# A change to a kernel

A Trainium2 kernel in raw Bass. Each change is traced through the code before it is run; then its result is given, and at the end why.

## The inputs

From the reference program:

~~~python
kernel_name = 'mk_conv_preact_d2_conv_nchw64_2e1203'
~~~

The reference program's inputs, by name, type and shape:

~~~text
x: float32 [8, 64, 256, 256]
L0_conv_weights1: float32 [64, 64, 32, 32]
L0_conv_weights2: float32 [64, 64, 32, 32]
L1_conv_Wq: float32 [64, 64]
L1_conv_bq: float32 [64]
L1_conv_Wk: float32 [64, 64]
L1_conv_bk: float32 [64]
L1_conv_Wv: float32 [64, 64]
L1_conv_bv: float32 [64]
L1_conv_Wo: float32 [8, 64]
L1_conv_bo: float32 [8]
~~~

## The kernel

This version passes the check below. Parts that the changes do not touch are left out, as marked.

~~~python
from contextlib import ExitStack
import concourse.bass as bass
import numpy as np
from concourse import mybir
F32 = mybir.dt.float32
I32 = mybir.dt.int32
U32 = mybir.dt.uint32
ALU = mybir.AluOpType
ACT = mybir.ActivationFunctionType
AX = mybir.AxisListType
P = 128
B, C, H, W = 8, 64, 256, 256
MODES = 32
KH = 2 * MODES
R = 4
GP = 512
J = GP // P
GROUPS = H * W // GP
GROUP_BITS = GROUPS.bit_length() - 1
NG = J * R
SEG = GROUPS // 4
TURN = 8
RX = 8
RR = 4
RP = 4
EPS = 1e-5
KV = 2 * C
QO = C + 2 * R
LAST = TURN - 1
HELPED = NG - 2
EARLY = J - 1
SPREAD = TURN - 1
PIECES = 4
C_DR = 0
C_DC = C_DR + 2 * KH
C_DH = C_DC + 2 * MODES
C_DW = C_DH + 2 * P
C_ID = C_DW + W
C_GX = C_ID + P
C_GY = C_GX + NG
C_GM = C_GY + GROUPS + TURN
C_END = C_GM + P
# ... lines 43 to 61 left out
    px = J * p[:, None] + np.arange(J)[None, :]
# ... lines 63 to 69 left out
def batches(eng, body):
    body(0, 0)
    with eng.Fori(0, (B - 2) // 2) as i:
        body(2 * i + 1, 1)
        body(2 * i + 2, 0)
    body(B - 1, 1)
def slots(eng, body, first=False, last=False, count=SEG):
    turns = count // TURN
    lo, hi = (1 if first else 0), (turns - 1 if last else turns)
    if first:
        for u in range(TURN):
            body(u, u)
    with eng.Fori(lo, hi) as t:
        for u in range(TURN):
            body(TURN * t + u, u)
    if last:
        for u in range(TURN):
            body(TURN * (turns - 1) + u, u)
def uses(s, u, ring):
    return (s - u) // TURN * (TURN // ring) + u // ring + 1
def buffer_of(u):
    return RR if u == LAST else u % RR
# ... lines 92 to 100 left out
def reached(s, lag):
    return not isinstance(s, int) or s >= lag
def value(eng, v):
    return v if isinstance(v, int) else eng.to_reg(v)
def at_least(eng, sem, value):
    if isinstance(value, int) and value <= 0:
        return
    eng.wait_ge(sem, value)
def spectral_conv_and_sampled_attention(nc, x, w1, w2, Wq, bq, Wk, bk, Wv, bv, Wo, bo, consts, out):
    ctx = ExitStack()
    with ctx:
        def sb(name, shape, dt=F32):
            return ctx.enter_context(nc.sbuf_tensor(name, shape, dt))
        def sem(name):
            return ctx.enter_context(nc.semaphore(name))
        def sems(name, n):
            return [sem(f"{name}{i}") for i in range(n)]
        x1 = nc.dram_tensor("x1", (B * GROUPS, C, GP), F32, kind="Internal").ap()
        tab = [nc.dram_tensor(f"kv_rows{i}", (H * W, KV), F32, kind="Internal").ap() for i in range(2)]
        x_planes = x.rearrange("b c (p j) w -> (b c) p (j w)", j=2)
        out_v = out.rearrange("b c (s g) w -> b c s (g w)", s=GROUPS)
        w_modes = [w.rearrange("i o x y -> i o (x y)") for w in (w1, w2)]
        tab_v = [t.rearrange("(g p j) c -> g p (j c)", p=P, j=J) for t in tab]
# ... lines 124 to 128 left out
        ident = cst[:, C_ID:C_GX]
# ... lines 130 to 133 left out
        wb = sb("wb", [C + 1, 3, C + 1])
        wob = sb("wob", [2 * R, C + 1])
        woT = sb("woT", [C + 1, 2 * R])
        waug = sb("waug", [C + 1, KV + QO])
        norm = sb("norm", [C + 1, C + 1])
        wkv = sb("wkv", [C + 1, KV])
        wqo = sb("wqo", [C + 1, 2, QO])
        xg = sb("xg", [C + 1, RX, GP])
        qs = sb("qs", [P, RR, J * C])
        idx = sb("idx", [P, RR, NG], U32)
        pos = sb("pos", [P, 2, NG])
        posi = sb("posi", [P, 2, NG], I32)
        posr = sb("posr", [P, 2, NG])
        above = sb("above", [P, 2, NG])
        rows = sb("rows", [P, RR + 1, NG, KV])
        xe = sb("xe", [C + 1, GP])
        pose = sb("pose", [P, 2, 2])
        posei = sb("posei", [P, 2, 2], I32)
        poser = sb("poser", [P, 2, 2])
        abovee = sb("abovee", [P, 2, 2])
        idxe = sb("idxe", [P, 2])
        idxt = sb("idxt", [2, P], I32)
        prod = sb("prod", [P, NG, C])
        pv = prod
        ysum = sb("ysum", [P, J, C])
        score = sb("score", [P, NG])
        xa = sb("xa", [P, RP, 2, GP])
        T1 = sb("T1", [P, 2, KH, C])
# ... lines 162 to 166 left out
        x1o = sb("x1o", [P, 2, 2, GP])
        xd = sb("xd", [C + 1, 2, 4, GP])
        V = xd[0:MODES, :, :, :].rearrange("m a g f -> m (a g f)").rearrange("m (o h k) -> m o h k", o=C, h=2)
        kvs = sb("kvs", [P, 2, 4, J * KV])
        Us = kvs[:, 0, 0:2, 0:W]
        bn = sb("bn", [P, C, 6])
        bnv = bn[:, :, :].rearrange("p c (e k) -> p c e k", e=2)
        msq = sb("msq", [P, C, 2])
# ... lines 175 to 184 left out
        def bank(name):
            return ctx.enter_context(nc.psum_tensor(name, [P, 512], F32))
        ps_qo = [bank("ps_qo0"), bank("ps_qo1")]
        ps_y = bank("ps_y")
        ps_m = bank("ps_m")
        off_early = ps_qo[0][:, J * QO:J * QO + 2 * R]
        idx_early = ps_qo[1][0:2, J * QO:J * QO + P]
        ps_a = bank("ps_a")
        ps_b = [bank(f"ps_b{i}") for i in range(3)]
        PM_SUM, PM_GS, PM_MB, PM_W = 0, 4, 64, 128
        q = ps_a[:, 0:J * C]
        attn = ps_a[:, J * C:J * C + NG]
        consts_loaded = sem("consts_loaded")
        weights_loaded = sem("weights_loaded")
        memsets_done = sem("memsets_done")
# ... lines 200 to 203 left out
        q_copied = sem("q_copied")
# ... lines 205 to 214 left out
        score_ready = sem("score_ready")
        attn_ready = sem("attn_ready")
        q_staged = sem("q_staged")
        pv_done = sem("pv_done")
        y_summed = sem("y_summed")
        y_ready = sem("y_ready")
        out_ready = sem("out_ready")
# ... lines 222 to 240 left out
        x1_written = sem("x1_written")
        x1_stored = sems("x1_stored", 2)
        xd_loaded = sems("xd_loaded", 2)
        kv_ready = sem("kv_ready")
        kv_copied = sem("kv_copied")
        kv_stored = sems("kv_stored", 2)
        mean_raw = sem("mean_raw")
        stat_step = sem("stat_step")
        sums_ready = sem("sums_ready")
# ... lines 250 to 252 left out
        wn_ready = sem("wn_ready")
        wkvqo_ready = sem("wkvqo_ready")
        STAT_STEPS = 11
        def lead(eng):
            eng.wait_ge(consts_loaded, 16)
        def table_complete(eng, b):
            stored = value(eng, 16 * (SEG // 2) * (b + 1))
            lead(eng)
            for k in range(2):
                eng.wait_ge(kv_stored[k], stored)
        def take_rows(eng, engine, which, landed, G, u, par, piece=0, pieces=1):
            if u == 0:
                return
# ... lines 266 to 273 left out
                skip_runtime_bounds_check_because="the positions are clamped to the image")
            for k, pixel in enumerate(picked):
                p = a + k
                eng.dma_start(rows[p:p + 1, RR, HELPED + which, :], tab[par][bass.ds(pixel, 1), :]).then_inc(landed, 16)
        block = ctx.enter_context(nc.Block())
        @block.sync
        def _(sp):
# ... lines 281 to 294 left out
            def load_mixing(n, s, u):
                if u % 2 == 0:
                    at_least(sp, mixed, SEG * n + s - 2)
                    for half in range(2):
                        sp.dma_start(wm[C * half:C * (half + 1), u // 2 % 2, :, :],
                                     w_modes[half][:, :, bass.ds(MODES * s, 2 * MODES)]).then_inc(wm_loaded[u // 2 % 2], 16)
            def load_groups(n, s, u):
                at_least(sp, kv_ready, GROUPS * n + 4 * s - 4)
                sp.dma_start(xd[0:C, u % 2, :, :], x1[bass.ds(GROUPS * n + 4 * s, 4), :, :].rearrange("g c f -> c g f")
                             ).then_inc(xd_loaded[u % 2], 16)
            def x1_complete(n):
                for k in range(2):
# ... lines 307 to 365 left out
                def slot_d(s, u):
                    store_and_load(G0 + 3 * SEG + s, u)
                    if isinstance(s, int) and s == 0:
                        x1_complete(n)
                    load_groups(n, s, u)
                    help_gather(G0 + 3 * SEG + s, u)
# ... lines 372 to 381 left out
        def _(pool):
            def gather(G, u, par):
                ready, used = value(pool, G + 1), value(pool, G - RR + 1)
                lead(pool)
                pool.wait_ge(idx_ready, ready)
                at_least(pool, pv_done, used)
                v = buffer_of(u)
                for k in range(HELPED if u == LAST else NG):
                    nc.gpsimd.indirect_dma_start(
                        out=rows[:, v, k, :], out_offset=None, in_=tab[par],
                        in_offset=bass.IndirectOffsetOnAxis(ap=idx[:, u % RR, k:k + 1], axis=0),
                    ).then_inc(gathered[v][k * 2 // NG], 16)
            def batch(b, par):
                table_complete(pool, b)
                slots(pool, lambda s, u: gather(GROUPS * b + s, u, par),
                      first=isinstance(b, int) and b == 0, count=GROUPS)
            batches(pool, batch)
        @block.tensor
        def _(pe):
            mm_ = nc.tensor.matmul
            pe.wait_ge(consts_loaded, 16)
            def rowdct(n, s, u):
                k = SEG * n + s
                at_least(pe, t1_written, k - 1)
                at_least(pe, kv_copied, GROUPS * n)
                pe.wait_ge(xa_loaded[u % RP], 16 * (2 * SEG // RP * n + uses(s, u, RP)))
                T = ps_b[u % 2][:, 0:4 * KH].rearrange("w (v i k) -> w v i k", v=2, i=2)
                for v in range(2):
                    for i in range(2):
                        for j in range(2):
                            a = j * W + v * P
                            last = mm_(T[:, v, i, :], xa[:, u % RP, i, a:a + P], Dr[:, j, :], start=(j == 0), stop=(j == 1))
                last.then_inc(rowdct_done, 1)
# ... lines 415 to 466 left out
            def stage_c(n, s, u):
                if not is_end(s):
                    columns(n, s, u)
                if reached(s, 1):
                    planes(n, s - 1, (u - 1) % TURN)
            def kv(n, s, u):
                pe.wait_ge(xd_loaded[u % 2], 16 * (SEG // 2 * n + uses(s, u, 2)))
                for i in range(4):
                    at_least(pe, kv_copied, GROUPS * n + 4 * s + i - 1)
                    px = xd[:, u % 2, i, :].rearrange("c (p j) -> c j p", j=J)
                    for j in range(J):
                        last = mm_(ps_b[i % 2][:, KV * j:KV * (j + 1)], px[:, j, :], wkv[:, :], start=True, stop=True)
                    last.then_inc(kv_ready, 1)
            def statistic(f):
                pe.wait_ge(stat_step, STAT_STEPS * f + 5)
                for q in range(2):
                    last = mm_(ps_m[0:C, PM_SUM + q:PM_SUM + q + 1], st[:, C * q:C * (q + 1)], ones[:, 0:1],
                               start=True, stop=True)
                last.then_inc(sums_ready, 1)
                pe.wait_ge(stat_step, STAT_STEPS * f + 6)
                mm_(ps_m[:, PM_GS:PM_GS + 2], gmean, cs[:, :], start=True, stop=True).then_inc(sums_ready, 1)
            def spread_mean(n):
                pe.wait_ge(mean_spread, 2 * n + 1)
                mm_(ps_m[:, PM_MB:PM_MB + C], ones[0:C, :], meanc, start=True, stop=True).then_inc(mean_spread, 1)
            def normalised_weights(n):
                pe.wait_ge(norm_ready, 2 * (n + 1))
                mm_(ps_m[0:C + 1, PM_W:PM_W + KV + QO], norm[:, :], waug[:, :], start=True, stop=True).then_inc(wn_ready, 1)
            def front(G, u, par):
                at_least(pe, q_copied, G - 1)
                pe.wait_ge(xg_loaded[u], 16 * uses(G, u, RX))
                px = xg[:, u, :].rearrange("c (p j) -> c j p", j=J)
                for j in range(J):
                    last = mm_(ps_qo[u % 2][:, QO * j:QO * (j + 1)], px[:, j, :], wqo[:, par, :], start=True, stop=True)
                if u == 0:
                    loaded = value(pe, 2 * G + 16)
                    lead(pe)
                    pe.wait_ge(xe_loaded, loaded)
                    last = mm_(off_early, xe[:, :].rearrange("c (p j) -> c j p", j=J)[:, EARLY, :], wqo[:, par, C:QO],
                               start=True, stop=True)
                if u == 1:
                    ready = value(pe, (G - 1) // TURN + 1)
                    lead(pe)
                    pe.wait_ge(idxe_ready, ready)
                    last = nc.tensor.transpose(idx_early, idxe[:, :], ident)
                last.then_inc(qo_ready, 1)
            def finish(G, u):
                summed, written = value(pe, G + 1), value(pe, G)
                lead(pe)
                pe.wait_ge(y_summed, summed)
                at_least(pe, out_ready, written)
                for j in range(J):
                    last = nc.tensor.transpose(ps_y[0:C, P * j:P * (j + 1)], ysum[:, j, :], ident)
                last.then_inc(y_ready, 1)
            slots(pe, lambda s, u: rowdct(0, s, u), first=True)
            pe.wait_ge(weights_loaded, 16 * 8)
            pe.wait_ge(memsets_done, 11)
            for i in range(3):
                nc.tensor.transpose(ps_m[0:C + 1, C * i:C * (i + 1)], wb[0:C, i, :], ident[0:C, 0:C])
            nc.tensor.transpose(ps_m[0:C + 1, 3 * C:3 * C + 2 * R], wob[:, :], ident[0:2 * R, 0:2 * R]
# ... lines 526 to 534 left out
            stage_c(0, SEG, 0)
            statistic(1)
            normalised_weights(0)
            pe.wait_ge(wkvqo_ready, 2)
            front(0, 0, 0)
            slots(pe, lambda s, u: kv(0, s, u), first=True)
            def batch(b, par):
                n = b + 1
                G0 = GROUPS * b
                first = isinstance(b, int) and b == 0
                def main(G, u, wpar=par, has_next=True):
                    if has_next:
                        front(G + 1, (u + 1) % TURN, wpar)
                    if not isinstance(G, int) or G >= 2:
                        finish(G - 2, (u - 2) % TURN)
                if isinstance(b, int) and b == B - 1:
                    slots(pe, lambda s, u: main(G0 + s, u, has_next=not (isinstance(s, int) and s == GROUPS - 1)),
                          last=True, count=GROUPS)
                    return
                def slot_a(s, u):
                    main(G0 + s, u)
                    rowdct(n, s, u)
                def slot_b(s, u):
                    main(G0 + SEG + s, u)
                    stage_b(n, s, u)
                def slot_c(s, u):
                    main(G0 + 2 * SEG + s, u)
                    stage_c(n, s, u)
                def slot_d(s, u):
                    main(G0 + 3 * SEG + s, u, 1 - par if isinstance(s, int) and s == SEG - 1 else par)
                    kv(n, s, u)
                slots(pe, slot_a, first=first)
                statistic(2 * n)
                spread_mean(n)
                slots(pe, slot_b, first=True)
                stage_b(n, SEG, 0)
                slots(pe, slot_c, first=True)
                stage_c(n, SEG, 0)
                statistic(2 * n + 1)
                normalised_weights(n)
                ready = value(pe, 2 * (n + 1))
                lead(pe)
                pe.wait_ge(wkvqo_ready, ready)
                slots(pe, slot_d, last=True)
            batches(pe, batch)
            finish(B * GROUPS - 2, TURN - 2)
            finish(B * GROUPS - 1, TURN - 1)
        @block.vector
        def _(dve):
            v_ = nc.vector
            v_.memset(ones[:, :], 1.0).then_inc(memsets_done, 1)
            v_.memset(xg[C:C + 1, :, :], 1.0).then_inc(memsets_done, 1)
            v_.memset(xd[C:C + 1, :, :, :], 1.0).then_inc(memsets_done, 1)
            v_.memset(xe[C:C + 1, :], 1.0).then_inc(memsets_done, 1)
            v_.memset(norm[C:C + 1, 0:C], 0.0).then_inc(memsets_done, 1)
            v_.memset(norm[C:C + 1, C:C + 1], 1.0).then_inc(memsets_done, 1)
            v_.memset(wb[C:C + 1, :, 0:C], 0.0).then_inc(memsets_done, 1)
            v_.memset(wb[C:C + 1, :, C:C + 1], 1.0).then_inc(memsets_done, 1)
            v_.memset(idx[:, :, :], 0).then_inc(memsets_done, 1)
            v_.memset(xds[:, :, :, :], 0.0).then_inc(memsets_done, 1)
            v_.memset(Vs[:, :, :], 0.0).then_inc(memsets_done, 1)
            dve.wait_ge(memsets_done, 11)
            dve.wait_ge(consts_loaded, 16)
            def plane_statistics(n, s, phase, planes):
                for i in range(2):
# ... lines 600 to 626 left out
            def stage_c(n, s, u):
                if reached(s, 1):
                    add_planes(n, s - 1, (u - 1) % TURN)
            def keep_kv(n, s, u):
                at_least(dve, kv_stored[u % 2], 16 * (SEG // 2 * n + uses(s, u, 2) - 1))
                for i in range(4):
                    dve.wait_ge(kv_ready, GROUPS * n + 4 * s + i + 1)
                    v_.tensor_copy(kvs[:, u % 2, i, :], ps_b[i % 2][:, :]).then_inc(kv_copied, 1)
            def statistic(n, phase):
                f = STAT_STEPS * (2 * n + phase)
                dve.wait_ge(bn_done, 2 * SEG * (2 * n + phase + 1))
# ... lines 638 to 669 left out
            def normalisation(n):
                v_.tensor_scalar(norm[0:C, 0:C], ident[0:C, 0:C], rstd[0:C, 0:1], None, op0=ALU.mult)\
                    .then_inc(norm_ready, 1)
                v_.scalar_tensor_tensor(out=norm[0:C, C:C + 1], in0=gs[0:C, 0:1], scalar=-1.0, in1=rstd[0:C, :],
                                        op0=ALU.mult, op1=ALU.mult).then_inc(norm_ready, 1)
            def front(G, s, u):
                off = ps_qo[u % 2][:, 0:QO * J].rearrange("p (j q) -> p j q", j=J)[:, :, C:QO]\
                    .rearrange("p j (r a) -> p j r a", a=2)
                px = pos[:, 0, :].rearrange("p (j r) -> p j r", j=J)
                py = pos[:, 1, :].rearrange("p (j r) -> p j r", j=J)
# ... lines 680 to 719 left out
            def attend(G, u):
                v = buffer_of(u)
                for k in range(2):
                    columns = (HELPED if u == LAST else NG) - NG // 2 if k else NG // 2
                    dve.wait_ge(gathered[v][k], 16 * columns * buffer_uses(G, u))
                if u == LAST:
                    dve.wait_ge(rows_from_sp, 16 * P * ((G - LAST) // TURN + 1))
                    dve.wait_ge(rows_from_act, 16 * P * ((G - LAST) // TURN + 1))
                dve.wait_ge(q_staged, G + 1)
                q_px = q.rearrange("p (j c) -> p j c", j=J).unsqueeze(2).broadcast_to([P, J, R, C])
                v_.tensor_tensor(prod[:, :, :].rearrange("p (j r) c -> p j r c", j=J),
                                 rows[:, v, :, 0:C].rearrange("p (j r) c -> p j r c", j=J), q_px, op=ALU.mult)\
                    .then_inc(prod_done, 1)
                dve.wait_ge(prod_done, G + 1)
                v_.tensor_reduce(score[:, :], prod[:, :, :], axis=AX.X, op=ALU.add).then_inc(score_ready, 1)
                dve.wait_ge(attn_ready, G + 1)
                v_.tensor_tensor(pv[:, :, :], rows[:, v, :, C:KV],
                                 attn.unsqueeze(2).broadcast_to([P, NG, C]), op=ALU.mult).then_inc(pv_done, 1)
                dve.wait_ge(pv_done, G + 1)
                v_.tensor_reduce(ysum[:, :, :], pv[:, :, :].rearrange("p (j r) c -> p j c r", j=J), axis=AX.X, op=ALU.add)\
                    .then_inc(y_summed, 1)
            def finish(G, u):
                dve.wait_ge(y_ready, G + 1)
                x1_px = xg[0:C, u, :].rearrange("c (p j) -> c j p", j=J)
                v_.tensor_tensor(x1_px, ps_y[0:C, :].rearrange("c (j p) -> c j p", j=J), x1_px, op=ALU.add)\
                    .then_inc(out_ready, 1)
# ... lines 746 to 751 left out
            statistic(0, 1)
            normalisation(0)
            front(0, 0, 0)
            slots(dve, lambda s, u: keep_kv(0, s, u), first=True)
            def batch(b, par):
                n = b + 1
                G0 = GROUPS * b
                first = isinstance(b, int) and b == 0
                def main(s, u, prepare=None, has_next=True):
                    G = G0 + s
                    if has_next:
                        front(G + 1, s + 1, (u + 1) % TURN)
                    if prepare:
                        prepare()
                    if not isinstance(G, int) or G >= 2:
                        finish(G - 2, (u - 2) % TURN)
                    if not isinstance(G, int) or G >= 1:
                        attend(G - 1, (u - 1) % TURN)
                if isinstance(b, int) and b == B - 1:
# ... lines 771 to 773 left out
                def slot_a(s, u):
                    main(s, u, lambda: rowdct_statistics(n, s, u))
                def slot_b(s, u):
                    main(SEG + s, u, lambda: scale_spectrum(n, s, u))
                def slot_c(s, u):
                    main(2 * SEG + s, u, lambda: stage_c(n, s, u))
# ... lines 780 to 784 left out
                stage_c(n, SEG, 0)
                statistic(n, 1)
                normalisation(n)
                slots(dve, lambda s, u: main(3 * SEG + s, u, lambda: keep_kv(n, s, u)))
            batches(dve, batch)
            finish(B * GROUPS - 2, TURN - 2)
            attend(B * GROUPS - 1, TURN - 1)
            finish(B * GROUPS - 1, TURN - 1)
        @block.scalar
        def _(act):
            def copy(o, i):
                return nc.scalar.activation(o, i, ACT.Copy)
# ... lines 797 to 833 left out
                    keep_modes(n, SEG - 1)
            def stage_channels(n, s, u):
                k = SEG * n + s
                act.wait_ge(memsets_done, 11)
                at_least(act, u_ready, k)
                for i in range(2):
                    last = copy(Vs[MODES * i:MODES * (i + 1), i, :],
# ... lines 841 to 852 left out
            def stage_c(n, s, u, rows_piece=None):
                if not is_end(s):
                    stage_channels(n, s, u)
                if rows_piece:
                    rows_piece(0)
                if reached(s, 2):
                    store_x1(n, s - 2, (u - 2) % TURN)
                if rows_piece:
                    rows_piece(1)
                    rows_piece(2)
                if not is_end(s):
                    keep_columns(n, s, u)
                else:
                    store_x1(n, SEG - 1, TURN - 1)
            def before_c(n):
                act.wait_ge(v_written, SEG * (n + 1))
                for k in range(2):
                    at_least(act, kv_stored[k], 16 * (SEG // 2) * n)
            def keep_kv(n, s, u, par, rows_piece=None):
                if rows_piece:
                    for i in range(PIECES - 1):
                        rows_piece(i)
                act.wait_ge(kv_copied, GROUPS * n + 4 * s + 4)
                act.dma_start(tab_v[par][bass.ds(4 * s, 4), :, :].rearrange("g p f -> p g f"), kvs[:, u % 2, :, :])\
                    .then_inc(kv_stored[u % 2], 16)
            def deviation(n, phase):
                act.wait_ge(stat_step, STAT_STEPS * (2 * n + phase) + 10)
                nc.scalar.activation(std[:, :], vare[:, :], ACT.Sqrt).then_inc(std_ready, 1)
            def keep_weights(n, par):
                act.wait_ge(wn_ready, n + 1)
                copy(wkv[:, :], ps_m[0:C + 1, PM_W:PM_W + KV]).then_inc(wkvqo_ready, 1)
                copy(wqo[:, par, :], ps_m[0:C + 1, PM_W + KV:PM_W + KV + QO]).then_inc(wkvqo_ready, 1)
            def front(G, u):
                act.wait_ge(qo_ready, G + 1)
                act.wait_ge(pos_step, 7 * G + 2)
                if u == 0:
                    act.wait_ge(early_step, 7 * (G // TURN) + 2)
                if u == 1:
                    at_least(act, rows_from_sp, 16 * P * ((G - 1) // TURN))
                    at_least(act, rows_from_act, 16 * P * ((G - 1) // TURN))
                    copy(idxt[:, :], idx_early).then_inc(idxt_ready, 1)
                at_least(act, q_staged, G - RR + 1)
                copy(qs[:, u % RR, :].rearrange("p (j c) -> p j c", j=J),
                     ps_qo[u % 2][:, 0:QO * J].rearrange("p (j q) -> p j q", j=J)[:, :, 0:C]).then_inc(q_copied, 1)
            def attend(G, u, rows_piece=None):
                act.wait_ge(q_copied, G + 1)
                at_least(act, pv_done, G)
                copy(q, qs[:, u % RR, :]).then_inc(q_staged, 1)
                if rows_piece:
                    rows_piece(PIECES - 1)
                act.wait_ge(score_ready, G + 1)
                nc.scalar.activation(attn, score[:, :], ACT.Sigmoid, scale=float(C) ** -0.5)\
                    .then_inc(attn_ready, 1)
# ... lines 906 to 918 left out
            deviation(0, 1)
            keep_weights(0, 0)
            front(0, 0)
            slots(act, lambda s, u: keep_kv(0, s, u, 0), first=True)
            def batch(b, par):
                n = b + 1
                G0 = GROUPS * b
                first = isinstance(b, int) and b == 0
                def main(G, u, prepare=None, has_next=True):
                    def rows_piece(i):
                        take_rows(act, mybir.EngineType.Activation, 1, rows_from_act, G, u, par, i, PIECES)
                    if has_next:
                        front(G + 1, (u + 1) % TURN)
                    if prepare:
                        prepare(rows_piece)
                    else:
                        for i in range(PIECES - 1):
                            rows_piece(i)
                    if not isinstance(G, int) or G >= 1:
                        attend(G - 1, (u - 1) % TURN, rows_piece)
                table_complete(act, b)
                if isinstance(b, int) and b == B - 1:
# ... lines 941 to 943 left out
                def slot_a(s, u):
                    main(G0 + s, u, lambda rows_piece: keep_rowdct(n, s, u, rows_piece))
                def slot_b(s, u):
                    main(G0 + SEG + s, u, lambda rows_piece: stage_b(n, s, u, rows_piece))
                def slot_c(s, u):
                    main(G0 + 2 * SEG + s, u, lambda rows_piece: stage_c(n, s, u, rows_piece))
                def slot_d(s, u):
                    main(G0 + 3 * SEG + s, u, lambda rows_piece: keep_kv(n, s, u, 1 - par, rows_piece))
                slots(act, slot_a, first=first)
                deviation(n, 0)
                act.wait_ge(t1_adjusted, 2 * (n + 1))
# ... lines 955 to 961 left out
                slots(act, slot_d)
            batches(act, batch)
            attend(B * GROUPS - 1, TURN - 1)
_INS = ["x", "L0_conv_weights1", "L0_conv_weights2", "L1_conv_Wq", "L1_conv_bq", "L1_conv_Wk", "L1_conv_bk",
        "L1_conv_Wv", "L1_conv_bv", "L1_conv_Wo", "L1_conv_bo"]
def kernel(**inputs):
    import numpy as _np
# ... lines 969 to 974 left out
    for name, a in named:
        arrays[f"in_{name}"] = a
        args.append(nc.dram_tensor(f"in_{name}", a.shape, _mybir.dt.from_np(a.dtype), kind="ExternalInput").ap())
    args.append(nc.dram_tensor("out_x", (B, C, H, W), _mybir.dt.float32, kind="ExternalOutput").ap())
# ... lines 979 to 982 left out
~~~

## The check

Each version is built for the chip and then run in the instruction-level simulator with its race detector on. The run must end, and the outputs must be finite and agree with the reference within bounds. A version can fail by a data race, a semaphore race, a deadlock, NaN or inf, wrong values, a read of memory that it has not written, or a refusal by the build. The simulator fills memory that was never written with NaN and refuses most reads of bytes that still belong to an earlier tile.

## Change 1, to the kernel above

~~~diff
--- before.py
+++ after.py
@@ -24,8 +24,8 @@
 RR = 4
 RP = 4
 EPS = 1e-5
-KV = 2 * C
-QO = C + 2 * R
+CA = C + 1
+QO = CA + 2 * R
 LAST = TURN - 1
 HELPED = NG - 2
 EARLY = J - 1
@@ -116,7 +116,7 @@
         def sems(name, n):
             return [sem(f"{name}{i}") for i in range(n)]
         x1 = nc.dram_tensor("x1", (B * GROUPS, C, GP), F32, kind="Internal").ap()
-        tab = [nc.dram_tensor(f"kv_rows{i}", (H * W, KV), F32, kind="Internal").ap() for i in range(2)]
+        tab = [nc.dram_tensor(f"x1_rows{i}", (H * W, C), F32, kind="Internal").ap() for i in range(2)]
         x_planes = x.rearrange("b c (p j) w -> (b c) p (j w)", j=2)
         out_v = out.rearrange("b c (s g) w -> b c s (g w)", s=GROUPS)
         w_modes = [w.rearrange("i o x y -> i o (x y)") for w in (w1, w2)]
@@ -134,18 +134,20 @@
         wb = sb("wb", [C + 1, 3, C + 1])
         wob = sb("wob", [2 * R, C + 1])
         woT = sb("woT", [C + 1, 2 * R])
-        waug = sb("waug", [C + 1, KV + QO])
+        waug = sb("waug", [CA, 3 * C + 2 * R])
         norm = sb("norm", [C + 1, C + 1])
-        wkv = sb("wkv", [C + 1, KV])
+        wv = sb("wv", [CA, 2, C])
+        qkT = sb("qkT", [C, 2 * CA])
+        yT = sb("yT", [CA, GP])
         wqo = sb("wqo", [C + 1, 2, QO])
         xg = sb("xg", [C + 1, RX, GP])
-        qs = sb("qs", [P, RR, J * C])
+        qs = sb("qs", [P, RR, J * CA])
         idx = sb("idx", [P, RR, NG], U32)
         pos = sb("pos", [P, 2, NG])
         posi = sb("posi", [P, 2, NG], I32)
         posr = sb("posr", [P, 2, NG])
         above = sb("above", [P, 2, NG])
-        rows = sb("rows", [P, RR + 1, NG, KV])
+        rows = sb("rows", [P, RR + 1, NG, CA])
         xe = sb("xe", [C + 1, GP])
         pose = sb("pose", [P, 2, 2])
         posei = sb("posei", [P, 2, 2], I32)
@@ -153,9 +155,9 @@
         abovee = sb("abovee", [P, 2, 2])
         idxe = sb("idxe", [P, 2])
         idxt = sb("idxt", [2, P], I32)
-        prod = sb("prod", [P, NG, C])
+        prod = sb("prod", [P, NG, CA])
         pv = prod
-        ysum = sb("ysum", [P, J, C])
+        ysum = sb("ysum", [P, J, CA])
         score = sb("score", [P, NG])
         xa = sb("xa", [P, RP, 2, GP])
         T1 = sb("T1", [P, 2, KH, C])
@@ -167,8 +169,8 @@
         x1o = sb("x1o", [P, 2, 2, GP])
         xd = sb("xd", [C + 1, 2, 4, GP])
         V = xd[0:MODES, :, :, :].rearrange("m a g f -> m (a g f)").rearrange("m (o h k) -> m o h k", o=C, h=2)
-        kvs = sb("kvs", [P, 2, 4, J * KV])
-        Us = kvs[:, 0, 0:2, 0:W]
+        xrows = sb("xrows", [P, 2, 4, J * C])
+        Us = xrows[:, 0, 0:2, 0:W]
         bn = sb("bn", [P, C, 6])
         bnv = bn[:, :, :].rearrange("p c (e k) -> p c e k", e=2)
         msq = sb("msq", [P, C, 2])
@@ -192,8 +194,10 @@
         ps_a = bank("ps_a")
         ps_b = [bank(f"ps_b{i}") for i in range(3)]
         PM_SUM, PM_GS, PM_MB, PM_W = 0, 4, 64, 128
-        q = ps_a[:, 0:J * C]
-        attn = ps_a[:, J * C:J * C + NG]
+        PM_QT = PM_W + 2 * C + 2 * R
+        PM_QK = PM_QT + 2 * CA
+        q = ps_a[:, 0:J * CA]
+        attn = ps_a[:, J * CA:J * CA + NG]
         consts_loaded = sem("consts_loaded")
         weights_loaded = sem("weights_loaded")
         memsets_done = sem("memsets_done")
@@ -215,6 +219,10 @@
         score_ready = sem("score_ready")
         attn_ready = sem("attn_ready")
         q_staged = sem("q_staged")
+        y_turned = sem("y_turned")
+        y_kept = sem("y_kept")
+        qk_ready = sem("qk_ready")
+        qk_done = sem("qk_done")
         pv_done = sem("pv_done")
         y_summed = sem("y_summed")
         y_ready = sem("y_ready")
@@ -241,9 +249,9 @@
         x1_written = sem("x1_written")
         x1_stored = sems("x1_stored", 2)
         xd_loaded = sems("xd_loaded", 2)
-        kv_ready = sem("kv_ready")
-        kv_copied = sem("kv_copied")
-        kv_stored = sems("kv_stored", 2)
+        rows_ready = sem("rows_ready")
+        rows_copied = sem("rows_copied")
+        rows_stored = sems("rows_stored", 2)
         mean_raw = sem("mean_raw")
         stat_step = sem("stat_step")
         sums_ready = sem("sums_ready")
@@ -259,7 +267,7 @@
             stored = value(eng, 16 * (SEG // 2) * (b + 1))
             lead(eng)
             for k in range(2):
-                eng.wait_ge(kv_stored[k], stored)
+                eng.wait_ge(rows_stored[k], stored)
         def take_rows(eng, engine, which, landed, G, u, par, piece=0, pieces=1):
             if u == 0:
                 return
@@ -274,7 +282,7 @@
                 skip_runtime_bounds_check_because="the positions are clamped to the image")
             for k, pixel in enumerate(picked):
                 p = a + k
-                eng.dma_start(rows[p:p + 1, RR, HELPED + which, :], tab[par][bass.ds(pixel, 1), :]).then_inc(landed, 16)
+                eng.dma_start(rows[p:p + 1, RR, HELPED + which, 0:C], tab[par][bass.ds(pixel, 1), :]).then_inc(landed, 16)
         block = ctx.enter_context(nc.Block())
         @block.sync
         def _(sp):
@@ -299,7 +307,7 @@
                         sp.dma_start(wm[C * half:C * (half + 1), u // 2 % 2, :, :],
                                      w_modes[half][:, :, bass.ds(MODES * s, 2 * MODES)]).then_inc(wm_loaded[u // 2 % 2], 16)
             def load_groups(n, s, u):
-                at_least(sp, kv_ready, GROUPS * n + 4 * s - 4)
+                at_least(sp, rows_ready, 2 * (SEG * n + s) - 2)
                 sp.dma_start(xd[0:C, u % 2, :, :], x1[bass.ds(GROUPS * n + 4 * s, 4), :, :].rearrange("g c f -> c g f")
                              ).then_inc(xd_loaded[u % 2], 16)
             def x1_complete(n):
@@ -388,7 +396,7 @@
                 v = buffer_of(u)
                 for k in range(HELPED if u == LAST else NG):
                     nc.gpsimd.indirect_dma_start(
-                        out=rows[:, v, k, :], out_offset=None, in_=tab[par],
+                        out=rows[:, v, k, 0:C], out_offset=None, in_=tab[par],
                         in_offset=bass.IndirectOffsetOnAxis(ap=idx[:, u % RR, k:k + 1], axis=0),
                     ).then_inc(gathered[v][k * 2 // NG], 16)
             def batch(b, par):
@@ -403,7 +411,7 @@
             def rowdct(n, s, u):
                 k = SEG * n + s
                 at_least(pe, t1_written, k - 1)
-                at_least(pe, kv_copied, GROUPS * n)
+                at_least(pe, rows_copied, 2 * SEG * n)
                 pe.wait_ge(xa_loaded[u % RP], 16 * (2 * SEG // RP * n + uses(s, u, RP)))
                 T = ps_b[u % 2][:, 0:4 * KH].rearrange("w (v i k) -> w v i k", v=2, i=2)
                 for v in range(2):
@@ -469,14 +477,20 @@
                     columns(n, s, u)
                 if reached(s, 1):
                     planes(n, s - 1, (u - 1) % TURN)
-            def kv(n, s, u):
-                pe.wait_ge(xd_loaded[u % 2], 16 * (SEG // 2 * n + uses(s, u, 2)))
-                for i in range(4):
-                    at_least(pe, kv_copied, GROUPS * n + 4 * s + i - 1)
-                    px = xd[:, u % 2, i, :].rearrange("c (p j) -> c j p", j=J)
-                    for j in range(J):
-                        last = mm_(ps_b[i % 2][:, KV * j:KV * (j + 1)], px[:, j, :], wkv[:, :], start=True, stop=True)
-                    last.then_inc(kv_ready, 1)
+            def turn_rows(n, s, u):
+                loaded = value(pe, 16 * (SEG // 2 * n + uses(s, u, 2)))
+                lead(pe)
+                pe.wait_ge(xd_loaded[u % 2], loaded)
+                for half in range(2):
+                    copied = value(pe, 2 * (SEG * n + s) + half - 1)
+                    lead(pe)
+                    at_least(pe, rows_copied, copied)
+                    for i in range(2):
+                        px = xd[0:C, u % 2, 2 * half + i, :].rearrange("c (p j) -> c j p", j=J)
+                        for j in range(J):
+                            at = C * (J * i + j)
+                            last = nc.tensor.transpose(ps_b[half][:, at:at + C], px[:, j, :], ident[0:C, 0:C])
+                    last.then_inc(rows_ready, 1)
             def statistic(f):
                 pe.wait_ge(stat_step, STAT_STEPS * f + 5)
                 for q in range(2):
@@ -490,7 +504,14 @@
                 mm_(ps_m[:, PM_MB:PM_MB + C], ones[0:C, :], meanc, start=True, stop=True).then_inc(mean_spread, 1)
             def normalised_weights(n):
                 pe.wait_ge(norm_ready, 2 * (n + 1))
-                mm_(ps_m[0:C + 1, PM_W:PM_W + KV + QO], norm[:, :], waug[:, :], start=True, stop=True).then_inc(wn_ready, 1)
+                mm_(ps_m[0:CA, PM_W:PM_QT], norm[:, :], waug[:, C:3 * C + 2 * R], start=True, stop=True)
+                mm_(ps_m[0:C, PM_QT:PM_QT + CA], waug[:, 2 * C:3 * C], norm[:, :], start=True, stop=True)
+                mm_(ps_m[0:C, PM_QT + CA:PM_QK], waug[:, 0:C], norm[:, :], start=True, stop=True).then_inc(wn_ready, 1)
+                ready = value(pe, n + 1)
+                lead(pe)
+                pe.wait_ge(qk_ready, ready)
+                mm_(ps_m[0:CA, PM_QK:PM_QK + CA], qkT[:, 0:CA], qkT[:, CA:2 * CA], start=True, stop=True)\
+                    .then_inc(qk_done, 1)
             def front(G, u, par):
                 at_least(pe, q_copied, G - 1)
                 pe.wait_ge(xg_loaded[u], 16 * uses(G, u, RX))
@@ -501,7 +522,7 @@
                     loaded = value(pe, 2 * G + 16)
                     lead(pe)
                     pe.wait_ge(xe_loaded, loaded)
-                    last = mm_(off_early, xe[:, :].rearrange("c (p j) -> c j p", j=J)[:, EARLY, :], wqo[:, par, C:QO],
+                    last = mm_(off_early, xe[:, :].rearrange("c (p j) -> c j p", j=J)[:, EARLY, :], wqo[:, par, CA:QO],
                                start=True, stop=True)
                 if u == 1:
                     ready = value(pe, (G - 1) // TURN + 1)
@@ -509,17 +530,22 @@
                     pe.wait_ge(idxe_ready, ready)
                     last = nc.tensor.transpose(idx_early, idxe[:, :], ident)
                 last.then_inc(qo_ready, 1)
-            def finish(G, u):
+            def turn_sums(G):
                 summed, written = value(pe, G + 1), value(pe, G)
                 lead(pe)
                 pe.wait_ge(y_summed, summed)
                 at_least(pe, out_ready, written)
                 for j in range(J):
-                    last = nc.tensor.transpose(ps_y[0:C, P * j:P * (j + 1)], ysum[:, j, :], ident)
-                last.then_inc(y_ready, 1)
+                    last = nc.tensor.transpose(ps_y[0:CA, P * j:P * (j + 1)], ysum[:, j, :], ident)
+                last.then_inc(y_turned, 1)
+            def project(G, wpar):
+                kept = value(pe, G + 1)
+                lead(pe)
+                pe.wait_ge(y_kept, kept)
+                mm_(ps_y[0:C, :], wv[:, wpar, :], yT[:, :], start=True, stop=True).then_inc(y_ready, 1)
             slots(pe, lambda s, u: rowdct(0, s, u), first=True)
             pe.wait_ge(weights_loaded, 16 * 8)
-            pe.wait_ge(memsets_done, 11)
+            pe.wait_ge(memsets_done, 12)
             for i in range(3):
                 nc.tensor.transpose(ps_m[0:C + 1, C * i:C * (i + 1)], wb[0:C, i, :], ident[0:C, 0:C])
             nc.tensor.transpose(ps_m[0:C + 1, 3 * C:3 * C + 2 * R], wob[:, :], ident[0:2 * R, 0:2 * R]
@@ -535,24 +561,27 @@
             stage_c(0, SEG, 0)
             statistic(1)
             normalised_weights(0)
-            pe.wait_ge(wkvqo_ready, 2)
+            pe.wait_ge(wkvqo_ready, 3)
             front(0, 0, 0)
-            slots(pe, lambda s, u: kv(0, s, u), first=True)
+            slots(pe, lambda s, u: turn_rows(0, s, u), first=True)
             def batch(b, par):
                 n = b + 1
                 G0 = GROUPS * b
                 first = isinstance(b, int) and b == 0
-                def main(G, u, wpar=par, has_next=True):
+                def main(G, u, wpar=par, has_next=True, vpar=par):
                     if has_next:
                         front(G + 1, (u + 1) % TURN, wpar)
+                    if not isinstance(G, int) or G >= 3:
+                        project(G - 3, vpar)
                     if not isinstance(G, int) or G >= 2:
-                        finish(G - 2, (u - 2) % TURN)
+                        turn_sums(G - 2)
                 if isinstance(b, int) and b == B - 1:
-                    slots(pe, lambda s, u: main(G0 + s, u, has_next=not (isinstance(s, int) and s == GROUPS - 1)),
-                          last=True, count=GROUPS)
+                    slots(pe, lambda s, u: main(G0 + s, u, has_next=not (isinstance(s, int) and s == GROUPS - 1),
+                                                vpar=1 - par if isinstance(s, int) and s < 3 else par),
+                          first=True, last=True, count=GROUPS)
                     return
                 def slot_a(s, u):
-                    main(G0 + s, u)
+                    main(G0 + s, u, vpar=1 - par if isinstance(s, int) and s < 3 else par)
                     rowdct(n, s, u)
                 def slot_b(s, u):
                     main(G0 + SEG + s, u)
@@ -562,8 +591,8 @@
                     stage_c(n, s, u)
                 def slot_d(s, u):
                     main(G0 + 3 * SEG + s, u, 1 - par if isinstance(s, int) and s == SEG - 1 else par)
-                    kv(n, s, u)
-                slots(pe, slot_a, first=first)
+                    turn_rows(n, s, u)
+                slots(pe, slot_a, first=True)
                 statistic(2 * n)
                 spread_mean(n)
                 slots(pe, slot_b, first=True)
@@ -572,13 +601,16 @@
                 stage_c(n, SEG, 0)
                 statistic(2 * n + 1)
                 normalised_weights(n)
-                ready = value(pe, 2 * (n + 1))
+                ready = value(pe, 3 * (n + 1))
                 lead(pe)
                 pe.wait_ge(wkvqo_ready, ready)
                 slots(pe, slot_d, last=True)
             batches(pe, batch)
-            finish(B * GROUPS - 2, TURN - 2)
-            finish(B * GROUPS - 1, TURN - 1)
+            project(B * GROUPS - 3, (B - 1) % 2)
+            turn_sums(B * GROUPS - 2)
+            project(B * GROUPS - 2, (B - 1) % 2)
+            turn_sums(B * GROUPS - 1)
+            project(B * GROUPS - 1, (B - 1) % 2)
         @block.vector
         def _(dve):
             v_ = nc.vector
@@ -586,6 +618,7 @@
             v_.memset(xg[C:C + 1, :, :], 1.0).then_inc(memsets_done, 1)
             v_.memset(xd[C:C + 1, :, :, :], 1.0).then_inc(memsets_done, 1)
             v_.memset(xe[C:C + 1, :], 1.0).then_inc(memsets_done, 1)
+            v_.memset(rows[:, :, :, C:CA], 1.0).then_inc(memsets_done, 1)
             v_.memset(norm[C:C + 1, 0:C], 0.0).then_inc(memsets_done, 1)
             v_.memset(norm[C:C + 1, C:C + 1], 1.0).then_inc(memsets_done, 1)
             v_.memset(wb[C:C + 1, :, 0:C], 0.0).then_inc(memsets_done, 1)
@@ -593,7 +626,7 @@
             v_.memset(idx[:, :, :], 0).then_inc(memsets_done, 1)
             v_.memset(xds[:, :, :, :], 0.0).then_inc(memsets_done, 1)
             v_.memset(Vs[:, :, :], 0.0).then_inc(memsets_done, 1)
-            dve.wait_ge(memsets_done, 11)
+            dve.wait_ge(memsets_done, 12)
             dve.wait_ge(consts_loaded, 16)
             def plane_statistics(n, s, phase, planes):
                 for i in range(2):
@@ -627,11 +660,12 @@
             def stage_c(n, s, u):
                 if reached(s, 1):
                     add_planes(n, s - 1, (u - 1) % TURN)
-            def keep_kv(n, s, u):
-                at_least(dve, kv_stored[u % 2], 16 * (SEG // 2 * n + uses(s, u, 2) - 1))
-                for i in range(4):
-                    dve.wait_ge(kv_ready, GROUPS * n + 4 * s + i + 1)
-                    v_.tensor_copy(kvs[:, u % 2, i, :], ps_b[i % 2][:, :]).then_inc(kv_copied, 1)
+            def keep_rows(n, s, u):
+                at_least(dve, rows_stored[u % 2], 16 * (SEG // 2 * n + uses(s, u, 2) - 1))
+                for half in range(2):
+                    dve.wait_ge(rows_ready, 2 * (SEG * n + s) + half + 1)
+                    v_.tensor_copy(xrows[:, u % 2, 2 * half:2 * half + 2, :].rearrange("p g f -> p (g f)"), ps_b[half][:, :])\
+                        .then_inc(rows_copied, 1)
             def statistic(n, phase):
                 f = STAT_STEPS * (2 * n + phase)
                 dve.wait_ge(bn_done, 2 * SEG * (2 * n + phase + 1))
@@ -673,7 +707,7 @@
                 v_.scalar_tensor_tensor(out=norm[0:C, C:C + 1], in0=gs[0:C, 0:1], scalar=-1.0, in1=rstd[0:C, :],
                                         op0=ALU.mult, op1=ALU.mult).then_inc(norm_ready, 1)
             def front(G, s, u):
-                off = ps_qo[u % 2][:, 0:QO * J].rearrange("p (j q) -> p j q", j=J)[:, :, C:QO]\
+                off = ps_qo[u % 2][:, 0:QO * J].rearrange("p (j q) -> p j q", j=J)[:, :, CA:QO]\
                     .rearrange("p j (r a) -> p j r a", a=2)
                 px = pos[:, 0, :].rearrange("p (j r) -> p j r", j=J)
                 py = pos[:, 1, :].rearrange("p (j r) -> p j r", j=J)
@@ -726,15 +760,16 @@
                     dve.wait_ge(rows_from_sp, 16 * P * ((G - LAST) // TURN + 1))
                     dve.wait_ge(rows_from_act, 16 * P * ((G - LAST) // TURN + 1))
                 dve.wait_ge(q_staged, G + 1)
-                q_px = q.rearrange("p (j c) -> p j c", j=J).unsqueeze(2).broadcast_to([P, J, R, C])
+                at_least(dve, y_summed, G)
+                q_px = q.rearrange("p (j c) -> p j c", j=J).unsqueeze(2).broadcast_to([P, J, R, CA])
                 v_.tensor_tensor(prod[:, :, :].rearrange("p (j r) c -> p j r c", j=J),
-                                 rows[:, v, :, 0:C].rearrange("p (j r) c -> p j r c", j=J), q_px, op=ALU.mult)\
+                                 rows[:, v, :, :].rearrange("p (j r) c -> p j r c", j=J), q_px, op=ALU.mult)\
                     .then_inc(prod_done, 1)
                 dve.wait_ge(prod_done, G + 1)
                 v_.tensor_reduce(score[:, :], prod[:, :, :], axis=AX.X, op=ALU.add).then_inc(score_ready, 1)
                 dve.wait_ge(attn_ready, G + 1)
-                v_.tensor_tensor(pv[:, :, :], rows[:, v, :, C:KV],
-                                 attn.unsqueeze(2).broadcast_to([P, NG, C]), op=ALU.mult).then_inc(pv_done, 1)
+                v_.tensor_tensor(pv[:, :, :], rows[:, v, :, :],
+                                 attn.unsqueeze(2).broadcast_to([P, NG, CA]), op=ALU.mult).then_inc(pv_done, 1)
                 dve.wait_ge(pv_done, G + 1)
                 v_.tensor_reduce(ysum[:, :, :], pv[:, :, :].rearrange("p (j r) c -> p j c r", j=J), axis=AX.X, op=ALU.add)\
                     .then_inc(y_summed, 1)
@@ -752,7 +787,7 @@
             statistic(0, 1)
             normalisation(0)
             front(0, 0, 0)
-            slots(dve, lambda s, u: keep_kv(0, s, u), first=True)
+            slots(dve, lambda s, u: keep_rows(0, s, u), first=True)
             def batch(b, par):
                 n = b + 1
                 G0 = GROUPS * b
@@ -761,10 +796,10 @@
                     G = G0 + s
                     if has_next:
                         front(G + 1, s + 1, (u + 1) % TURN)
+                    if not isinstance(G, int) or G >= 3:
+                        finish(G - 3, (u - 3) % TURN)
                     if prepare:
                         prepare()
-                    if not isinstance(G, int) or G >= 2:
-                        finish(G - 2, (u - 2) % TURN)
                     if not isinstance(G, int) or G >= 1:
                         attend(G - 1, (u - 1) % TURN)
                 if isinstance(b, int) and b == B - 1:
@@ -785,10 +820,11 @@
                 stage_c(n, SEG, 0)
                 statistic(n, 1)
                 normalisation(n)
-                slots(dve, lambda s, u: main(3 * SEG + s, u, lambda: keep_kv(n, s, u)))
+                slots(dve, lambda s, u: main(3 * SEG + s, u, lambda: keep_rows(n, s, u)))
             batches(dve, batch)
+            finish(B * GROUPS - 3, TURN - 3)
+            attend(B * GROUPS - 1, TURN - 1)
             finish(B * GROUPS - 2, TURN - 2)
-            attend(B * GROUPS - 1, TURN - 1)
             finish(B * GROUPS - 1, TURN - 1)
         @block.scalar
         def _(act):
@@ -834,7 +870,7 @@
                     keep_modes(n, SEG - 1)
             def stage_channels(n, s, u):
                 k = SEG * n + s
-                act.wait_ge(memsets_done, 11)
+                act.wait_ge(memsets_done, 12)
                 at_least(act, u_ready, k)
                 for i in range(2):
                     last = copy(Vs[MODES * i:MODES * (i + 1), i, :],
@@ -867,21 +903,24 @@
             def before_c(n):
                 act.wait_ge(v_written, SEG * (n + 1))
                 for k in range(2):
-                    at_least(act, kv_stored[k], 16 * (SEG // 2) * n)
-            def keep_kv(n, s, u, par, rows_piece=None):
+                    at_least(act, rows_stored[k], 16 * (SEG // 2) * n)
+            def keep_rows(n, s, u, par, rows_piece=None):
                 if rows_piece:
                     for i in range(PIECES - 1):
                         rows_piece(i)
-                act.wait_ge(kv_copied, GROUPS * n + 4 * s + 4)
-                act.dma_start(tab_v[par][bass.ds(4 * s, 4), :, :].rearrange("g p f -> p g f"), kvs[:, u % 2, :, :])\
-                    .then_inc(kv_stored[u % 2], 16)
+                act.wait_ge(rows_copied, 2 * (SEG * n + s) + 2)
+                act.dma_start(tab_v[par][bass.ds(4 * s, 4), :, :].rearrange("g p f -> p g f"), xrows[:, u % 2, :, :])\
+                    .then_inc(rows_stored[u % 2], 16)
             def deviation(n, phase):
                 act.wait_ge(stat_step, STAT_STEPS * (2 * n + phase) + 10)
                 nc.scalar.activation(std[:, :], vare[:, :], ACT.Sqrt).then_inc(std_ready, 1)
             def keep_weights(n, par):
                 act.wait_ge(wn_ready, n + 1)
-                copy(wkv[:, :], ps_m[0:C + 1, PM_W:PM_W + KV]).then_inc(wkvqo_ready, 1)
-                copy(wqo[:, par, :], ps_m[0:C + 1, PM_W + KV:PM_W + KV + QO]).then_inc(wkvqo_ready, 1)
+                copy(wv[:, par, :], ps_m[0:CA, PM_W:PM_W + C]).then_inc(wkvqo_ready, 1)
+                copy(wqo[:, par, CA:QO], ps_m[0:CA, PM_W + 2 * C:PM_QT]).then_inc(wkvqo_ready, 1)
+                copy(qkT[:, :], ps_m[0:C, PM_QT:PM_QK]).then_inc(qk_ready, 1)
+                act.wait_ge(qk_done, n + 1)
+                copy(wqo[:, par, 0:CA], ps_m[0:CA, PM_QK:PM_QK + CA]).then_inc(wkvqo_ready, 1)
             def front(G, u):
                 act.wait_ge(qo_ready, G + 1)
                 act.wait_ge(pos_step, 7 * G + 2)
@@ -893,7 +932,11 @@
                     copy(idxt[:, :], idx_early).then_inc(idxt_ready, 1)
                 at_least(act, q_staged, G - RR + 1)
                 copy(qs[:, u % RR, :].rearrange("p (j c) -> p j c", j=J),
-                     ps_qo[u % 2][:, 0:QO * J].rearrange("p (j q) -> p j q", j=J)[:, :, 0:C]).then_inc(q_copied, 1)
+                     ps_qo[u % 2][:, 0:QO * J].rearrange("p (j q) -> p j q", j=J)[:, :, 0:CA]).then_inc(q_copied, 1)
+            def keep_sums(G):
+                act.wait_ge(y_turned, G + 1)
+                at_least(act, y_ready, G)
+                copy(yT[:, :], ps_y[0:CA, :]).then_inc(y_kept, 1)
             def attend(G, u, rows_piece=None):
                 act.wait_ge(q_copied, G + 1)
                 at_least(act, pv_done, G)
@@ -919,7 +962,7 @@
             deviation(0, 1)
             keep_weights(0, 0)
             front(0, 0)
-            slots(act, lambda s, u: keep_kv(0, s, u, 0), first=True)
+            slots(act, lambda s, u: keep_rows(0, s, u, 0), first=True)
             def batch(b, par):
                 n = b + 1
                 G0 = GROUPS * b
@@ -934,6 +977,8 @@
                     else:
                         for i in range(PIECES - 1):
                             rows_piece(i)
+                    if not isinstance(G, int) or G >= 2:
+                        keep_sums(G - 2)
                     if not isinstance(G, int) or G >= 1:
                         attend(G - 1, (u - 1) % TURN, rows_piece)
                 table_complete(act, b)
@@ -948,7 +993,7 @@
                 def slot_c(s, u):
                     main(G0 + 2 * SEG + s, u, lambda rows_piece: stage_c(n, s, u, rows_piece))
                 def slot_d(s, u):
-                    main(G0 + 3 * SEG + s, u, lambda rows_piece: keep_kv(n, s, u, 1 - par, rows_piece))
+                    main(G0 + 3 * SEG + s, u, lambda rows_piece: keep_rows(n, s, u, 1 - par, rows_piece))
                 slots(act, slot_a, first=first)
                 deviation(n, 0)
                 act.wait_ge(t1_adjusted, 2 * (n + 1))
@@ -962,6 +1007,8 @@
                 slots(act, slot_d)
             batches(act, batch)
             attend(B * GROUPS - 1, TURN - 1)
+            keep_sums(B * GROUPS - 2)
+            keep_sums(B * GROUPS - 1)
 _INS = ["x", "L0_conv_weights1", "L0_conv_weights2", "L1_conv_Wq", "L1_conv_bq", "L1_conv_Wk", "L1_conv_bk",
         "L1_conv_Wv", "L1_conv_bv", "L1_conv_Wo", "L1_conv_bo"]
 def kernel(**inputs):
~~~

### Trace

1. The hunks, in order.
   - Constants: `KV` goes. `CA = 65` and `QO = CA + 2 * R = 73`.
   - DRAM: `tab` rows shrink to C = 64 floats.
   - SBUF: `waug` is written as [65, 200]. `wkv` becomes `wv` [65, 2, 64], `qkT` [64, 130] and `yT` [65, 512] are new, and `qs`, `rows`, `prod`, `ysum` become 65 wide. `kvs` becomes `xrows`.
   - PSUM: `PM_QT`, `PM_QK`, `q` and `attn` move inside `ps_m` and `ps_a`.
   - Semaphores: `y_turned`, `y_kept`, `qk_ready`, `qk_done` are new; `kv_*` become `rows_*`.
   - Sync, activation and pool DMAs write `rows[..., 0:C]`; `load_groups` has a new count.
   - PE: `kv` becomes `turn_rows`, `normalised_weights` gains matmuls, `finish` splits into `turn_sums` and `project`, and slots and tail change.
   - DVE: a `rows` memset, `keep_rows`, 65-wide `attend`, `finish` delayed to G-3, a new tail.
   - ACT: `keep_rows`, `keep_weights`, `keep_sums`, a new tail.

2. Column sums. QO*J = 292, so `off_early` is 292:300 and `idx_early` is 292:420. `q` is 0:260 and `attn` 260:276. PM_QT = 128+128+8 = 264, PM_QK = 264+130 = 394, and its end is 459. All fit in 512 fp32, one bank. `rows` falls from 40960 to 5*16*65*4 = 20800 bytes per partition, so space shrinks.

3. Is the algebra right? `waug` keeps 200 columns, and the old slices used k, v, then q and offsets. The first matmul takes v, q, offsets: v goes to PM_W, and offsets to PM_W+128:264, which `keep_weights` copies into `wqo[:, par, CA:QO]` (8 columns). `waug[:, 2C:3C].T @ norm` is the transposed normalised q weight [64, 65]; k is alike. The product `qkT[:, 0:CA].T @ qkT[:, CA:]` is Wq'Wk'^T [65, 65]. The score is then the augmented pixel times this matrix times [x1 row, 1]. The weighted row sum times `wv` gives the value with its bias. The algebra closes. The lines that write `waug` are left out.

4. Is column C of `rows` written before its first read? `v_.memset(rows[:, :, :, C:CA], 1.0)` precedes `dve.wait_ge(memsets_done, 12)`, and the memsets number twelve: ones, xg, xd, xe, rows, norm twice, wb twice, idx, xds, Vs. The gathers touch only 0:C, so the bytes are disjoint.

5. `turn_rows`, k = SEG*n+s. Half 0 waits `rows_copied` >= 2k-1, the copy of half 0 in slot k-1. Half 1 waits 2k, the copy of half 1 in slot k-1. For k=0 the waits are absent or zero. Columns reach 64*7+64 = 512. `load_groups` waits `rows_ready` >= 2k-2, which is slot k-2 fully turned, the earlier reader of `xd[u % 2]`. `rowdct` waits 2*32*n, all copies of the earlier batches. `Us` needs W = 256 = J*C columns, which is exact.

6. `normalised_weights` and `keep_weights`. ACT waits `wn_ready`, copies three pieces, and the last raises `qk_ready`. PE waits for it before writing PM_QK in the same bank, and ACT is strict FIFO, so its reads are over. ACT waits `qk_done` before reading PM_QK. `wkvqo_ready` gets three increments per image, matching `3 * (n + 1)`. Both sides reach this point after stage C, so no cycle is visible.

7. `wv` parity. `project(G - 3, vpar)` at s = 0, 1, 2 belongs to the previous image, and `1 - par` is chosen there because `first=True` makes s an int. At b=0 the guard `G >= 3` skips those. Rewriting `wv[:, 1 - par]` happens after slot_c, long past s = 2. The last image has par 1, and the tail uses `(B - 1) % 2` = 1.

8. `ps_y` and `yT`. `turn_sums(G)` waits `out_ready` >= G, so `finish(G-1)` has read the bank. `keep_sums(G)` waits `y_turned` >= G+1 and `y_ready` >= G, so `project(G-1)` has read `yT`. `project(G)` waits `y_kept` >= G+1. No two engines meet on the bank.

9. Deadlock in a middle slot, G=100. PE: front(101), project(97), turn_sums(98). `project(97)` needs keep_sums(97), in ACT's main(99). `turn_sums(98)` needs attend(98), in DVE's main(99), and finish(97), in DVE's main(100) before its attend. ACT's keep_sums(98) then frees ACT's attend(99), and so DVE's attend(99). No cycle on the printed lines; the waits inside the stages are partly left out.

10. `ysum`. Formerly DVE's `finish(G-1)`, waiting on `y_ready` raised by the transposes, preceded `attend(G)`, so those reads were over before `ysum` was rewritten. What keeps PE's read of sum G-1 ahead of DVE's write of sum G now? In the steady state DVE's `attend(99)` waits `q_staged` >= 100. ACT raises that after `keep_sums(98)`, which waits `y_turned` >= 99, the end of turn_sums(98). The loop is guarded through ACT.

11. The tail, with B*GROUPS = 1024. The last main is G=1023: ACT does keep_sums(1021) and attend(1022), PE does project(1020) and turn_sums(1021), and DVE does finish(1020) and attend(1022). After it:
   - ACT: attend(1023), keep_sums(1022), keep_sums(1023).
   - PE: project(1021), turn_sums(1022), project(1022), turn_sums(1023), project(1023).
   - DVE: finish(1021), attend(1023), finish(1022), finish(1023).

   Here ACT's `attend(1023)` comes before `keep_sums(1022)`, so the guard of step 10 is gone for this pair. Does another wait replace it?

12. DVE's attend(1023) waits `gathered`, `rows_from_sp`, `rows_from_act`, `q_staged` >= 1024, `y_summed` >= 1023 (its own), `prod_done`, `attn_ready` >= 1024 and `pv_done`. ACT's attend(1023) waits `q_copied` >= 1024, `pv_done` >= 1023 and `score_ready` >= 1024. ACT's newest `y_turned` wait is >= 1022, i.e. turn_sums(1021). DVE's `finish(1021)` waits `y_ready` >= 1022, raised by project(1021), which PE issues before turn_sums(1022). The transposes of turn_sums(1022) start only once `out_ready` >= 1022, which finish(1021) raises just ahead of attend(1023). Their only signal is `y_turned` = 1023, and its first waiter is keep_sums(1022), behind ACT's attend(1023). The pool waits on `idx_ready`, `pv_done` and stored rows, none of which follows these transposes.

13. So PE's `nc.tensor.transpose(ps_y[0:CA, ...], ysum[:, j, :], ident)` for 1022 and DVE's `tensor_reduce(ysum[:, :, :], ...)` for 1023 touch the same SBUF bytes with no ordering. In time the transposes probably win, since three large DVE operations precede the reduce, but no semaphore says so. The DVE main of the last image (lines 771-773) is left out, yet both tails and both `attend` wait lists are printed.

14. `prod`: `at_least(dve, y_summed, G)` covers the rewrite after the reduce. The tail order has no deadlock: finish(1021), turn_sums(1022), keep_sums(1022), project(1022), finish(1022), turn_sums(1023) follow in turn.

15. Weighing. Shapes, algebra, counts, parity and the steady loop hold. The one fault is the unordered read and write of `ysum` at the last two groups, made by moving DVE's `attend(B * GROUPS - 1)` ahead of finish(1022) while ACT's `keep_sums(B * GROUPS - 2)` stands behind its attend. Values would likely be right, so the race detector is what should object. The forecast is a data race on `ysum`.

Verdict before the run: it fails with a data race (chance of passing: 10 in 100).

### Result

The version failed with a data race.

~~~text
RaceCondition: Single-core race (core 0)
WRITE(ysum) without proper synchronization with prior op READ(ysum) which is PE instruction #26708, but this WRITE is only synchronized with PE instructions through #26707.
Prior Instruction I-37713 :  PE Matmult wait:S[out_ready]>=1022 out=[dt.float32@ps_y_set:[[512, 65], [1, 128]]] in=[dt.float32@cst_set+704:[[1112, 128], [1, 128]], dt.float32@ysum_set:[[260, 128], [1, 65]]] start_tensor_calc=True stop_tensor_calc=True is_transpose=True tile_size=(128, 128) tile_position=(0, 0) 
Current Instruction I-50586 : DVE TensorReduce wait:S[pv_done]>=1024 out=[dt.float32@ysum_set:[[260, 128], [1, 260]]] in=[dt.float32@prod_set:[[1040, 128], [260, 4], [1, 65], [65, 4]]] op=AluOpType.add axis=AxisListType.X  update:S[y_summed]++1
~~~

## Trying a fix

Step 13 found this fault: PE #26708 (I-37713, `out_ready` >= 1022) is a `ysum` transpose of `turn_sums(1022)`, and I-50586 (`pv_done` >= 1024) is the reduce of `attend(1023)`. Putting `keep_sums(1022)` before `attend(1023)` in ACT's tail restores the guard of step 10.

~~~diff
--- before.py
+++ after.py
@@ -1007,6 +1007,6 @@
                 slots(act, slot_d)
             batches(act, batch)
+            keep_sums(B * GROUPS - 2)
             attend(B * GROUPS - 1, TURN - 1)
-            keep_sums(B * GROUPS - 2)
             keep_sums(B * GROUPS - 1)
 _INS = ["x", "L0_conv_weights1", "L0_conv_weights2", "L1_conv_Wq", "L1_conv_bq", "L1_conv_Wk", "L1_conv_bk",
~~~

ACT now raises `q_staged` 1024 only after `y_turned` reaches 1023, so DVE's last reduce follows the transposes. The new risk is a cycle, but `turn_sums(1022)` needs only `y_summed` 1023 and `out_ready` 1022, both raised before DVE's `attend(1023)`. No count or space changes. The message comes near the end of the PE stream, so little is left to hide, though the left-out stores of the last groups could still object. Chance of passing: 90 in 100.

The patched version passed the check.

The run confirms that the message is gone and that no deadlock, wrong value or further race follows; the patched version was not run on a chip. The patch cures the fault by giving the tail the steady loop's order. It gives up one overlap: ACT's `attend(1023)`, and so DVE's first product for that group, can no longer run beside the transposes of `turn_sums(1022)`. The forecast's unease about the stores rested on left-out lines.

## Why change 1 failed

The deciding rule is that bytes which another engine still reads may be rewritten only after a wait that follows those reads. It comes from the message and from the Trainium skill's overview, which calls unsynced concurrent access a real hazard.

Before the change DVE's tail ran `finish(1022)`, which waited for the transposes' own `y_ready`, before `attend(1023)`. On a chip the hazard exists, but three DVE operations on about 1040 elements each stand between `finish(1021)` and the reduce, so the transposes have likely finished; actual harm is not run.

The trace in hindsight. The forecast before the first run was right, and steps 11 to 13 decided it. The result settles the question of step 11, whether some other wait replaces ACT's, as step 12 answered it: none does. That the steady loop is guarded through ACT (step 10) agrees with the report falling in the tail, and the patched version shows no deadlock or wrong values behind it. Step 3 rested on the unprinted writes of `waug`, step 7 on the unprinted call of `keep_weights` inside ACT's batches, and step 9 on stages partly left out; step 11 took the last DVE and ACT batches from each engine's `main`, with both slot loops unprinted.

To carry over. When a software pipeline gains a stage and a buffer is protected only through another engine's order of calls, check that the hand-written tail keeps that order for the last groups, or has another wait that follows the reads.
